# A change to a kernel

A Trainium2 kernel in raw Bass. Each change is traced through the code before it is run; then its result is given, and at the end why.

## The inputs

The reference program's inputs, by name, type and shape:

~~~text
x: float32 [6250, 128]
src: int32 [200000]
dst: int32 [200000]
edge_attr_32: float32 [200000, 32]
L0_gnn_W1: float32 [128, 128]
L0_gnn_b1: float32 [128]
L0_gnn_W2: float32 [128, 128]
L0_gnn_b2: float32 [128]
L1_gnn_W1: float32 [160, 128]
L1_gnn_b1: float32 [128]
L1_gnn_W2: float32 [256, 128]
L1_gnn_b2: float32 [128]
~~~

## The kernel

This version passes the check below. Parts that the changes do not touch are left out, as marked.

~~~python
import itertools
from contextlib import ExitStack
import concourse.bass as bass
from concourse import mybir
F32 = mybir.dt.float32
F32R = mybir.dt.float32r
BF16 = mybir.dt.bfloat16
F16 = mybir.dt.float16
I32 = mybir.dt.int32
ALU = mybir.AluOpType
ACT = mybir.ActivationFunctionType
AX = mybir.AxisListType
P = 128
N = 6250
E = 200000
D = 128
DE = 32
GB = 4
NG = 13
NB = GB * NG
NP = NB * P
GN = GB * P
TC = 4
CE = TC * P
SLOTS = 8
# ... lines 26 to 56 left out
RANGES = 24
RT = 32
DT = RANGES * RT
ROW_WORDS = DE + 2
RANGE_ROWS = P * SB
PERM_ROWS = RANGES * RANGE_ROWS + DT * P
# ... lines 63 to 66 left out
UNIT_TILES = [4, 3] * 7
DU = len(UNIT_TILES)
LO_UNITS = 4
LO_PARTS = -(-DU // LO_UNITS)
LO_BLOCKS = sum(UNIT_TILES[:LO_UNITS])
LO_TURNED_AT = (7, DU + 10)
LO_LOADED_AT = ({DU - 4: (0, 1), DU - 2: (2,), DU: (3,)}, {2 * DU - 1: (0, 1), 2 * DU: (2,), 2 * DU + 1: (3,)})
FIRST_TURN = DT // (SLOTS * TC)
PAIRS = RANGES // 2
PAIR_UNITS = 2 * DU
PAIR_TURNS = 2
PAIR_CHUNKS = PAIR_TURNS * SLOTS
LAST_CHUNKS = (TURNS - FIRST_TURN) * SLOTS - (PAIRS - 1) * PAIR_CHUNKS
MESSAGE_CHUNKS = (PAIRS - 1) * PAIR_CHUNKS + LAST_CHUNKS
PAIR_STEPS = PAIR_UNITS + 2
# ... lines 82 to 87 stand in the diff
SPLITS = [tuple(half_visits[k:k + 2]) for k in range(0, len(half_visits), 2)] + [(k,) for n, k in WHOLE_RUNS for _ in range(n)]
SPLITS += (NW - len(SPLITS)) * [(1, 1)]
VISITS = [sum(k) for k in SPLITS]
KEYS_OF_VISIT = [KEYS // len(SPLITS[w]) for w in range(NW) for _ in range(VISITS[w])]
UNITS = -(-sum(VISITS) // UNIT)
# ... lines 93 to 108 left out
assert NP >= SB * P - 1 + P and TARGETS < SB * P and EP >= E and NCH % SLOTS == 0 and NT % (2 * HT) == 0
assert STRIPS % 2 == 1 and LAST_WIDTH % W == 0 and len(VISITS) == NW and KEYS <= 512 and SB == 12 * SEGS + 1 and STRIP % P == 0
assert SEG % BANKS == 0
assert DT % (SLOTS * TC) == 0 and LAST_CHUNKS % SLOTS == 0 and RANGES % 2 == 0 and DU % 2 == 0 and sum(UNIT_TILES) == SB and RT % 2 == 0
assert DT * P >= RANGE_ROWS
assert RANGES % 2 == 0 and LO_BLOCKS * P * 2 <= RT * ROW_WORDS * 4
assert all((b - a) * SB <= 512 for a, b in TILE_GROUPS) and RT * P < OWN_EDGE and RANGES % RANK_BATCH == 0
assert sum(PACED) + sum(PHASED) == RANGES and P % UNIT == 0
def build(nc, t, out):
    with ExitStack() as ctx:
# ... lines 119 to 135 left out
        ident, iota, partition, spare_row = consts[:, 0:P], consts[:, P:2 * P], consts[:, 2 * P:2 * P + 1], consts[:, 2 * P + 1:kept]
# ... lines 137 to 149 left out
        edge_w = sb("edge_w", [P, TC, D])
        upd_w = sb("upd_w", [P, 2, D])
        bias_row = sb("bias_row", [P, D])
        agg = sb("agg", [P, NP])
        count = sb("count", [P, NB])
        degree = sb("degree", [P, NB])
        dinv = sb("dinv", [P, NB])
        inv_count = sb("inv_count", [P, NB])
        region_a = sb("region_a", [P, SB * STRIP])
        dst_rel = sb("dst_rel", [P, NT])
        with ExitStack() as overlaid:
            def beside(name, shape, dt=F32):
# ... lines 162 to 167 stand in the diff
            a = used[0]
            used[0] += columns
            assert used[0] <= SB * STRIP
            return region_a[:, a:a + columns].bitcast(dt)
        dst_i = carve(NT, I32)
        part_i = carve(NT, I32)
# ... lines 174 to 176 left out
        hot_hi = carve(HT * NB, BF16).rearrange("p (s t n) -> p s t n", s=2, t=HT)
        tile_min = carve(NT, I32)
        tile_max = carve(NT, I32)
        rows_i = carve(CQ * CE, I32)
# ... lines 181 to 186 left out
        h2 = region_a[:, SB * STRIP - NP:SB * STRIP]
        attr = carve(SLOTS * P).rearrange("p (s d) -> p s d", s=SLOTS)
        landed = [carve(SB * ROW_WORDS, I32).rearrange("p (b c) -> p b c", c=ROW_WORDS) for _ in range(2)]
        block_lo_i = carve(SB, I32)
# ... lines 191 to 193 left out
        message_rows = carve(NT - DT, I32)
        x_first = -(-(NP - SB * STRIP // 2) // P) * P
        assert used[0] <= SB * STRIP - NP and 0 < x_first < NP
        parts = region_b[:].bitcast(BF16).rearrange("p (h k d) -> p h k d", h=NB, k=PARTS)
        visit_edges = region_a[:, VB * 2 * P:VB * 4 * P].bitcast(I32).rearrange("p (v k e) -> p v k e", v=VB, k=2)
        node_tiles = region_b[:, 0:SB * P].rearrange("p (b e) -> p b e", b=SB)
        x1 = region_b[:, 0:NB * D].rearrange("p (b d) -> p b d", d=D)
        a = SB * P
        blank = region_b[:, a:a + SB * ROW_WORDS].bitcast(I32)
        a += SB * ROW_WORDS
        block_of_edge = region_b[:, a:a + DT // 2].bitcast(BF16)
        a += DT // 2
        edge_src = region_b[:, a:a + DT].bitcast(I32)
        a += DT
# ... lines 208 to 216 stand in the diff
        region_c = sb("region_c", [P, max(at_key + UNIT * KEYS, NB * D)])
        assert SB * 2 * D + WIDE_SLOTS * WIDE_BLOCKS * 2 * STRIP <= NB * PARTS * D // 2 + max(at_key + UNIT * KEYS, NB * D)
        visit_keys = region_c[:, 0:at_lo].bitcast(F16)
        visit_lo = region_c[:, at_lo:at_src].bitcast(BF16)
        hot_src = region_c[:, at_src:at_key].bitcast(BF16).rearrange("p (k s u) -> p k s u", k=2, u=UNIT)
# ... lines 222 to 232 left out
        messages_of = region_c[:, 0:NB * D].rearrange("p (b d) -> p b d", d=D)
        visit_plan = sb("visit_plan", [P, 2, VB], I32)
        visit_start = sb("visit_start", [P, VB], I32)
        visit_row = sb("visit_row", [P, VB], I32)
        starts = sb("starts", [P, 3, NB])
        starts_i = sb("starts_i", [NB, P], I32)
        ends_i = sb("ends_i", [SB, P], I32)
        per_node = sb("per_node", [SB, P])
        tile_of = sb("tile_of", [P, SB])
        tile_of_i = sb("tile_of_i", [P, SB], I32)
        below = sb("below", [P, SB])
        mixed_i = sb("mixed_i", [1, 1], I32)
        mixed_f = sb("mixed_f", [1, 1])
        chunk_window = sb("chunk_window", [1, 3, NCH], I32)
        row_min = sb("row_min", [P, CQ * TC], I32)
        row_max = sb("row_max", [P, CQ * TC], I32)
        found = sb("found", [P, 4])
        judged = sb("judged", [1, 4])
        flag = sb("flag", [1, 1], I32)
        idx = sb("idx", [P, 2, HALF * TC], I32)
        slot_of_edge = sb("slot_of_edge", [P, DT], I32)
        rows_or_lows = sb("rows_or_lows", [P, max(2 * RT * ROW_WORDS + P * UNIT, SB * P // 2)], I32)
# ... lines 255 to 261 left out
        range_base = sb("range_base", [P, RANGES + 1], I32)
        range_width = sb("range_width", [P, RANGES], I32)
        range_over = sb("range_over", [P, 2, RANGES])
        range_bad = sb("range_bad", [P, 1])
        rows = sb("rows", [P, SLOTS, TC * D])
        onehot = sb("onehot", [P, 2, TC, CW])
        onehot_x = sb("onehot_x", [P, TC, P])
        iota_x = sb("iota_x", [P, P])
# ... lines 270 to 275 stand in the diff
        rstd = sb("rstd", [P, 2, GB])
        eps = sb("eps", [P, 1])
        root = sb("root", [P, NB])
        atleast1 = iota_x[:, 0:NB]
# ... lines 280 to 289 left out
        rest = [onehot_x[:], onehot[:].rearrange("p k t n -> p (k t n)").rearrange("p (b d) -> p b d", d=D)]
        ps_sum = [ps("ps_sum0", [P, 512]), ps("ps_sum1", [P, 512])]
        ps_extra = ps("ps_extra", [P, 512])
# ... lines 293 to 295 left out
        ps_turn = ps("ps_turn", [P, 512])
        ps_node = ps("ps_node", [P, 512])
        ps_feat = ps("ps_feat", [P, 512])
        turn_bank, node_bank, own_bank = [ps_turn, ps_pre[0]], [ps_node, ps_pre[1]], [ps_feat, ps_extra]
        count_banks = [ps_pre[0], ps_pre[1], ps_turn, ps_extra]
# ... lines 301 to 338 left out
        G = {k: sem(f"node_{k}") for k in (
            "stats", "moments", "std", "normed", "turned", "sums", "back", "x1",
            "feat", "products", "tab", "biased", "own_turned", "own", "part", "rest", "h2")}
# ... lines 342 to 356 left out
        def gather_sems(name, every=True, apart=HALF):
            gathered = [sem(f"gathered_{s}_{name}") for s in range(SLOTS // apart)]
            return {"every": every, "apart": apart, "gathered": gathered} | {k: sem(f"{k}_{name}") for k in (
                "idx_a", "idx_b", "onehot", "summed", "added") + every * ("x_onehot", "x_summed", "x_added")}
        full_passes = [gather_sems(f"full_{n}") for n in range(2)]
        msg_pass = gather_sems("msg", True, 1)
        attr_loaded = [sem("attr_loaded_a"), sem("attr_loaded_b")]
        pre_ready = sem("pre_ready")
        rows_added = sem("rows_added")
# ... lines 366 to 372 stand in the diff
        def parts_upto(n, groups):
            return (NG * PARTS + groups) if n else groups * PARTS
        def widened_upto(k, p, engine):
            return k * WIDENED_BY.count(engine) + WIDENED_BY[:p].count(engine)
# ... lines 377 to 388 left out
        def unit_tiles(u):
            first = sum(UNIT_TILES[:u])
            return first, UNIT_TILES[u]
# ... lines 392 to 395 left out
        def mixed_of(engine):
            engine.wait_ge(edges_read, 1)
            return engine.value_load(mixed_i[0:1, 0:1], min_val=0, max_val=1)
# ... lines 399 to 430 left out
        def _(sp):
# ... lines 432 to 473 left out
            def load_attributes(turn, h):
                sp.dma_start(attr[:, h * HALF:(h + 1) * HALF],
                             t["attr_t"][:, bass.ds((turn + FIRST_TURN) * SLOTS + h * HALF, HALF)]).then_inc(attr_loaded[h], 16)
            def load_mixed():
                def load_pair(k, turns, last):
                    for i in range(turns):
                        for h in range(2):
                            sp.wait_ge(rows_added, k * PAIR_CHUNKS + (i * SLOTS + HALF * h + HALF + 2))
                            load_attributes(k * PAIR_TURNS + (i + 1), h)
                            if (i, h) == (1, 0) and not last:
                                sp.wait_ge(B["prepared"], k * 2 + 1)
                                sp.sem_inc(held["sp"], 1)
                                sp.wait_ge(B["staged"], k * PAIR_UNITS + DU)
                                load_blocks(k + 1, 0)
                    if not last:
                        sp.wait_ge(B["prepared"], k * 2 + 2)
                        sp.sem_inc(held["sp"], 1)
                        sp.wait_ge(B["staged"], k * PAIR_UNITS + PAIR_UNITS)
                        load_blocks(k + 1, 1)
                for j in range(2):
                    sp.wait_ge(scattered[j], RANGES // 2 * RT * 16)
# ... lines 495 to 497 left out
            def load_edges(e, messages=False):
# ... lines 499 to 503 left out
                with sp.Fori(0, TURNS) as i:
                    for h in range(2):
                        if messages:
                            sp.wait_ge(e["added"], i * SLOTS + HALF * (h + 1))
# ... lines 508 to 510 left out
                    for h in range(2):
                        for s in range(h * HALF, (h + 1) * HALF, e["apart"]):
                            sp.wait_ge(e["gathered"][s // e["apart"]], (i + 1) * (16 * TC * e["apart"]))
# ... lines 514 to 575 left out
        def _(pool):
            def gather_turn(e, n, i):
                for h in range(2):
                    pool.wait_ge(e["idx_" + "ab"[h]], i * 16 + 16)
                    for k in range(HALF * TC):
                        s, j = h * HALF + k // TC, k % TC
                        if j == 0:
                            pool.wait_ge(e["added"], i * SLOTS + s + 1)
# ... lines 584 to 591 left out
            def gather_messages():
                e = msg_pass
                pool.wait_ge(message_inputs_loaded, 16 * (TC + 1))
                for c in range(MESSAGE_CHUNKS):
                    s = c % SLOTS
                    for j in range(TC):
                        if j == 0:
                            pool.wait_ge(e["added"], c + 1)
# ... lines 600 to 637 left out
            with pool.If(mixed < 1):
                tiles = t["dst_rows"].rearrange("r q (t e) -> (r q t) e", e=P)
                for q, blocks in enumerate(SEARCHES):
                    pool.wait_ge(tiles_found, q + 1)
                    for b in blocks:
                        nc.gpsimd.indirect_dma_start(
                            node_tiles[:, b].bitcast(I32), None, tiles,
                            bass.IndirectOffsetOnAxis(ap=tile_of_i[:, b:b + 1], axis=0)).then_inc(node_tiles_gathered[q // 3], 16)
            pool.wait_ge(starts_moved, 16)
            for b in range(VB):
                nc.gpsimd.indirect_dma_start(
                    visit_start[:, b:b + 1], None, starts_dram,
                    bass.IndirectOffsetOnAxis(ap=visit_plan[:, 0, b:b + 1], axis=0)).then_inc(starts_gathered, 16)
            pool.wait_ge(visit_rows_ready, 1)
            for b in range(VB):
                nc.gpsimd.indirect_dma_start(
                    visit_edges[:, b].rearrange("p k e -> p (k e)"), None, t["edge_rows"],
                    bass.IndirectOffsetOnAxis(ap=visit_row[:, b:b + 1], axis=0)).then_inc(visits_gathered, 16)
            pool.wait_ge(blanked, 16 * (RANGES + 1))
            def full(n):
# ... lines 658 to 660 left out
                if n:
                    pool.wait_ge(G["rest"], NG * PARTS)
                gather(full_passes[n], n)
            ranges = iter(range(RANGES))
            for n in range(3):
# ... lines 666 to 674 left out
                if n == 1:
                    beside = [next(ranges) for _ in range(PACED[1])]
# ... lines 677 to 689 left out
        def _(pe):
            mm = nc.tensor.matmul
# ... lines 692 to 694 left out
            with pe.If(mixed > 0):
# ... lines 696 to 707 left out
                mm(ps_turn[:, 0:NB], above, count[:], start=True, stop=True).then_inc(counted, 1)
                mm(ps_feat[:, 0:NB], ones[:], count[:], start=True, stop=True).then_inc(counted, 1)
            rank_banks = [ps_pre[0], ps_pre[1], ps_turn, ps_feat]
            def sum_ranks(r):
                pe.wait_ge(rank_hot, r + 1)
                for c, (t0, t1) in enumerate(TILE_GROUPS):
# ... lines 714 to 717 left out
                    mm(out_cols, minus_upto[:], tile_first(block_hot[r % 2])[:, t0:t1], start=False, stop=True).then_inc(rank_summed, 1)
# ... lines 719 to 721 left out
            nc.tensor.transpose(ps_sum[0][0:NB, 0:P], starts[:, 0], ident).then_inc(starts_turned, 1)
            for r in range(RANKS_BEFORE_STARTS, RANKS_BEFORE_STARTS + 2):
                sum_ranks(r)
            with pe.If(mixed < 1):
                pe.wait_ge(per_node_ready, 1)
                nc.tensor.transpose(ps_sum[1][:, 0:SB], per_node[:], ident[0:SB, 0:SB]).then_inc(starts_turned, 1)
# ... lines 728 to 733 left out
            def node_phase(n):
# ... lines 735 to 766 left out
                for g in range(NG):
# ... lines 768 to 770 left out
                    if n == 2 and g == FIRST_LOWS_AT[1]:
                        pe.wait_ge(B["prepared"], 1)
                        mm(ps_sum[0][0:SB, 0:P], block_lo[0][:, 0:SB], ident_bf[:], start=True, stop=True).then_inc(B["lo_turned"], 1)
# ... lines 774 to 779 left out
            def sum_chunk(e, i, s, lhs):
# ... lines 781 to 791 left out
                pe.wait_ge(e["added"], c + 7)
# ... lines 793 to 795 left out
                last.then_inc(e["summed"], 1)
            def edge_turn(e, i, messages=False):
                def before(s):
                    if not messages and s % e["apart"] == 0:
                        pe.wait_ge(e["gathered"][s // e["apart"]], (i + 1) * (16 * TC * e["apart"]))
                    if messages:
# ... lines 802 to 804 left out
                        mm(ps_pre[s % 2][:], attr[:, s], edge_w[:].rearrange("p j d -> p (j d)"), start=True, stop=True).then_inc(pre_ready, 1)
# ... lines 806 to 848 left out
            def shared(n):
                pe.wait_ge(G["part"], parts_upto(n, NG))
                if n:
                    pe.wait_ge(G["rest"], NG * PARTS)
# ... lines 853 to 877 left out
            def full(n):
                pe.sem_inc(full_passes[n]["summed"], 2)
# ... lines 880 to 892 left out
            mm(ps_turn[0:1, 0:P], found[:, 0:1], ident, start=True, stop=True).then_inc(flag_ready, 1)
            mm(ps_extra[0:1, 0:1], found[:, 3:4], ones[:, 0:1], start=True, stop=True).then_inc(flag_ready, 1)
            pe.wait_ge(flag_ready, 4)
            flagged = pe.value_load(flag[0:1, 0:1], min_val=0, max_val=1)
# ... lines 897 to 903 left out
            def messages_mixed():
                e = msg_pass
                banks = [ps_node, ps_feat, ps_sum[1]]
                pe.sem_inc(e["summed"], 2)
                pe.sem_inc(B["pre"], 2)
                pe.sem_inc(B["summed"], 2)
                def products_of(k, c):
                    pe.wait_ge(rows_added, k * PAIR_CHUNKS + c + 2)
                    if c % HALF == 0:
                        pe.wait_ge(attr_loaded[c % SLOTS // HALF], (k * PAIR_TURNS + c // SLOTS) * 16 + 16)
                    for q in range(2):
                        for half in range(2):
                            part = slice(half * P // 2, (half + 1) * P // 2)
                            last = mm(pre_halves[:, half, q], attr[part, (c + q) % SLOTS],
                                      edge_w[part, half * 2:half * 2 + 2].rearrange("p j d -> p (j d)"), start=True, stop=True)
                    last.then_inc(pre_ready, 2)
                def sums_of(k, c):
                    pe.wait_ge(msgs_ready, k * PAIR_CHUNKS + c + 1)
                    pe.wait_ge(e["added"], k * PAIR_CHUNKS + c + SLOTS)
                    pe.wait_ge(e["onehot"], k * PAIR_CHUNKS + c + 1)
                    for j in range(TC):
                        last = mm(ps_sum[0][:, 0:CW], rows[:, c % SLOTS, j * D:(j + 1) * D], onehot[:, c % 2, j, 0:CW],
                                  start=(j == 0), stop=(j == TC - 1))
# ... lines 927 to 932 stand in the diff
                    n = unit_tiles(u % DU)[1]
                    pe.wait_ge(B["staged"], k * PAIR_UNITS + u + 1)
                    nc.tensor.transpose(banks[u % 3][0:n * DE, 0:P], unit_attr[u % 2][:, 0:n * DE], ident
                                        ).then_inc(B["turned"], 1)
                def block_products(k, u):
                    b0, n = unit_tiles(u % DU)
                    pe.wait_ge(B["attr"], k * PAIR_UNITS + u + 1)
                    mm(banks[u % 3][:, 0:n * D], attr_turned[u % 2][0:n * DE, :], edge_w[0:n * DE, 0:n].rearrange("p j d -> p (j d)"),
                       start=True, stop=False, skip_group_check=True)
                    pe.wait_ge(B["source"], k * PAIR_UNITS + u + 2)
                    for j in range(n):
                        last = mm(banks[u % 3][:, j * D:(j + 1) * D], source_hot[u % 2][:, j * P:(j + 1) * P], messages_of[:, b0 + j],
                                  start=False, stop=(j == n - 1), skip_group_check=True)
# ... lines 946 to 959 stand in the diff
                        if c is not None and c % 2 == 0 and (not last or c + 2 < chunks):
                            products_of(k, c + 2)
                        if u < PAIR_UNITS:
                            turn_attr(k, u)
                        if c is not None:
# ... lines 965 to 970 stand in the diff
                            turn_lows(k, 1)
                        if u == LO_TURNED_AT[1] and not last:
                            turn_lows(k + 1, 0)
                pe.wait_ge(B["msgs"], 2)
                products_of(0, 0)
# ... lines 976 to 981 stand in the diff
            with pe.If(flagged < 1):
                messages_mixed()
            with pe.If(flagged > 0):
                pe.sem_inc(msg_pass["summed"], 2)
                with pe.Fori(0, TURNS) as i:
                    edge_turn(msg_pass, i, True)
            for g in range(NG):
                pe.wait_ge(fin["free"], max(g, 1))
                for b in range(GB):
                    mm(node_bank[g % 2][:, b * D:(b + 1) * D], h2[:, g * GN + b * P:g * GN + (b + 1) * P], upd_w[:, 0],
                       start=True, stop=True)
                for b in range(GB):
                    last = mm(own_bank[g % 2][:, b * D:(b + 1) * D], agg[:, g * GN + b * P:g * GN + (b + 1) * P], upd_w[:, 1],
# ... lines 995 to 997 left out
        def _(act):
# ... lines 999 to 1002 left out
            with act.If(mixed < 1):
                for b in range(SB):
                    if b:
                        act.wait_ge(searched, b)
                    nc.scalar.activation(searched_out, greatest, ACT.Sign, bias=minus_node[:, b:b + 1],
                                         accum_out=below[:, b:b + 1]).then_inc(searched, 1)
                for q, blocks in enumerate(SEARCHES):
                    act.wait_ge(node_tiles_gathered[q // 3], 16 * (len(blocks) if q == 3 else SEARCHES[2][-1] + 1))
                    for b in blocks:
                        nc.scalar.activation(node_tiles[:, b], node_tiles[:, b].bitcast(I32), ACT.Sign, bias=node_half[:, b:b + 1], scale=-1.0,
# ... lines 1013 to 1015 left out
            def store_lows(k, r, first=False):
# ... lines 1017 to 1019 left out
                nc.scalar.activation(lo_turned, ps_sum[0][0:SB, 0:P] if first else ps_turn[0:SB, 0:P], ACT.Copy).then_inc(B["lo_evicted"], 1)
                act.wait_ge(B["lo_evicted"], k * 2 + r + 2)
                act.dma_start(lo_dram[r].rearrange("(b e) -> b e", e=P), lo_turned).then_inc(B["lo_stored"], 16)
            def node_phase(n):
# ... lines 1024 to 1027 left out
                def features(g):
# ... lines 1029 to 1037 left out
                    if n == 2:
                        nc.scalar.activation(h2[:, g * GN:(g + 1) * GN], turn_bank[g % 2][:], ACT.Relu).then_inc(G["h2"], 1)
# ... lines 1040 to 1137 left out
            act.wait_ge(blanked, 16 * (RANGES + 1))
# ... lines 1139 to 1146 left out
            act.sem_inc(B["lo_evicted"], 1)
            node_phase(2)
            act.wait_ge(G["h2"], NG)
            def messages_mixed():
                banks = [ps_node, ps_feat, ps_sum[1]]
                act.sem_inc(B["msgs"], 2)
# ... lines 1153 to 1161 left out
                def message(k, c):
                    act.wait_ge(rows_added, k * PAIR_CHUNKS + c + 3)
                    nc.scalar.activation(rows[:, c % SLOTS], rows[:, c % SLOTS], ACT.Relu).then_inc(msgs_ready, 1)
                def stage_attr(k, u):
                    b0, n = unit_tiles(u % DU)
                    if u % DU == 0:
                        act.wait_ge(B[f"landed_{u // DU}"], k * 16 + 16)
                    nc.scalar.activation(unit_attr[u % 2][:, 0:n * DE].rearrange("p (b c) -> p b c", c=DE),
                                         landed[u // DU][:, b0:b0 + n, 0:DE].bitcast(F32), ACT.Copy).then_inc(B["staged"], 1)
                def take_attr(k, u):
                    n = unit_tiles(u % DU)[1]
                    act.wait_ge(B["turned"], k * PAIR_UNITS + u + 1)
                    act.wait_ge(B["pre"], k * PAIR_UNITS + u + 1)
                    nc.scalar.activation(attr_turned[u % 2][0:n * DE, :], banks[u % 3][0:n * DE, 0:P], ACT.Copy
                                         ).then_inc(B["attr"], 1)
                def block_message(k, u):
# ... lines 1178 to 1184 stand in the diff
                        if c is not None and (not last or c + 1 < chunks):
                            message(k, c + 1)
                        if u + 1 < PAIR_UNITS:
                            stage_attr(k, u + 1)
                        elif u + 1 == PAIR_UNITS and not last:
                            stage_attr(k + 1, 0)
                        if u < PAIR_UNITS:
                            take_attr(k, u)
                        if 1 <= u <= PAIR_UNITS:
# ... lines 1194 to 1196 left out
                        for i in LO_LOADED_AT[0].get(u, ()):
                            load_lows(k, 1, i, k * PAIR_UNITS + (min(LO_UNITS * (i + 1), DU) + 1))
                        if u == LO_TURNED_AT[1] + 1 and not last:
                            store_lows(k + 1, 0)
                        for i in LO_LOADED_AT[1].get(u, ()):
                            if not last:
                                load_lows(k + 1, 0, i, k * PAIR_UNITS + (DU + min(LO_UNITS * (i + 1), DU) + 1))
                stage_attr(0, 0)
                act.wait_ge(scattered[0], RANGES // 2 * RT * 16)
                load_lows(0, 0, 0)
                act.wait_ge(scattered[1], RANGES // 2 * RT * 16)
                for i in range(1, LO_PARTS):
                    load_lows(0, 0, i)
                message(0, 0)
                with act.Fori(0, PAIRS - 1) as k:
# ... lines 1212 to 1218 stand in the diff
                    for s in range(SLOTS):
                        act.wait_ge(rows_added, i * SLOTS + s + 3)
                        nc.scalar.activation(rows[:, s], rows[:, s], ACT.Relu).then_inc(msgs_ready, 1)
                act.wait_ge(e["added"], SLOTS + NCH)
            with act.If(flagged < 1):
# ... lines 1224 to 1227 left out
        def _(dve):
            v = nc.vector
            steps = [0]
            def link(ins):
                steps[0] += 1
                ins.then_inc(dve_did, 1)
                dve.wait_ge(dve_did, steps[0])
# ... lines 1235 to 1248 left out
            v.tensor_reduce(row_min[0:CR, :], row, AX.X, ALU.min)
            link(v.tensor_reduce(row_max[0:CR, :], row, AX.X, ALU.max))
            dve.drain()
# ... lines 1252 to 1267 left out
            dve.drain()
# ... lines 1269 to 1273 left out
            def take_ranks(r):
                n = len(TILE_GROUPS)
                at = r % RANK_BATCH * RT
                for c, (t0, t1) in enumerate(TILE_GROUPS):
                    dve.wait_ge(rank_summed, r * n + c + 1)
                    v.tensor_reduce(slot_f[0][:, at + t0:at + t1],
                                    [ps_pre[0], ps_pre[1], ps_turn, ps_feat][c][:, 0:(t1 - t0) * SB].rearrange("p (t b) -> p t b", b=SB),
                                    AX.X, ALU.max).then_inc(rank_taken, 1)
# ... lines 1282 to 1336 left out
            with dve.If(mixed > 0):
                v.tensor_single_scalar(part_i, dst_i, P - 1, ALU.bitwise_and)
                dve.drain()
                v.tensor_copy(dst_lo, part_i)
                dve.drain()
                v.tensor_single_scalar(part_i, dst_i, 7, ALU.arith_shift_right)
                dve.drain()
# ... lines 1344 to 1354 left out
                dve.drain()
# ... lines 1356 to 1358 left out
                dve.drain()
                v.tensor_tensor_scan(starts[:, 2], starts[:, 1], starts[:, 1], 0.0, ALU.add, ALU.bypass)
                dve.drain()
                v.tensor_tensor(starts[:, 2], starts[:, 2], starts[:, 1], ALU.subtract)
                dve.drain()
                v.tensor_tensor(starts[:, 0], starts[:, 2], ps_turn[:, 0:NB], ALU.add).then_inc(starts_ready, 1)
                dve.drain()
                hist_steps = steps[0]
                rank_edges(range(RANKS_BEFORE_STARTS))
            with dve.Else():
                steps[0] = hist_steps
                for q, blocks in enumerate(SEARCHES):
# ... lines 1371 to 1373 left out
                    dve.drain()
                    v.tensor_scalar(tile_of[:, at], tile_of[:, at], float(NT - 1), None, ALU.min)
                    dve.drain()
                    v.tensor_copy(tile_of_i[:, at], tile_of[:, at])
                    dve.drain()
# ... lines 1379 to 1382 left out
                dve.drain()
# ... lines 1384 to 1387 left out
            v.tensor_copy(starts_i[:], ps_sum[0][0:NB, 0:P]).then_inc(starts_int, 1)
            rank_edges(range(RANKS_BEFORE_STARTS, RANKS_BEFORE_STARTS + 2))
            with dve.If(mixed < 1):
                dve.wait_ge(starts_int, 1)
                dve.wait_ge(starts_moved, 32)
                v.tensor_tensor(per_node[:], ends_i[:], starts_i[0:SB, :], ALU.subtract).then_inc(per_node_ready, 1)
# ... lines 1394 to 1396 left out
            with dve.If(mixed < 1):
                dve.wait_ge(starts_turned, 2)
                v.tensor_copy(count[:, 0:SB], ps_sum[1][:, 0:SB])
                dve.drain()
# ... lines 1401 to 1435 left out
            def prepare(k, r):
# ... lines 1437 to 1440 left out
                dve.drain()
                v.tensor_copy(block_lo[r][:, 0:SB], block_lo_i)
                dve.drain()
                dve.sem_inc(B["prepared"], 1)
            def node_phase(n):
# ... lines 1446 to 1477 left out
                def rests(g):
                    k = group(n, g)
                    if n:
                        blocks = blocks_of(g)
                        dve.wait_ge(G["part"], parts_upto(n, g + 1))
                        v.tensor_tensor(halves[:, blocks, 1], tab[g % 2][:, 0:blocks.stop - blocks.start], halves[:, blocks, 0].bitcast(F32),
                                        ALU.subtract).then_inc(G["rest"], 1)
                        return
                    for j in range(PARTS - 1):
                        if k:
                            dve.wait_ge(G["part"], (k - 1) * PARTS + j + 2)
                        if j:
                            dve.wait_ge(G["rest"], k * (PARTS - 1) + 1)
                        whole = rest[0] if j else tab[g % 2]
                        v.tensor_tensor(rest[j], whole, upper(whole), ALU.subtract).then_inc(G["rest"], 1)
# ... lines 1493 to 1524 left out
            def edge_turn(e, i, messages=False):
# ... lines 1526 to 1535 left out
                def add(s):
                    c = i * SLOTS + s
                    at = i * SLOTS + s
                    if e["every"]:
                        more = dve.value_load(chunk_window[0:1, 1, bass.ds(at, 1)], min_val=0, max_val=NP // CW)
                        with dve.If(more > 0):
                            a = dve.value_load(chunk_window[0:1, 2, bass.ds(at, 1)], min_val=0, max_val=NCH * (NP // CW))
                            v.tensor_copy(iota_x[:], iota)
                            dve.drain()
                            with dve.Fori(0, more) as k:
                                v.tensor_scalar(iota_x[:], iota_x[:], float(CW), None, ALU.add)
                                dve.drain()
# ... lines 1548 to 1552 left out
                                v.tensor_tensor(w, w, ps_extra[:, 0:CW], ALU.add).then_inc(e["x_added"], 1)
                                dve.drain()
                    dve.wait_ge(e["summed"], c + 3)
                    dve.wait_ge(e["added"], c + SLOTS)
                    w = agg[:, bass.ds(bases[s], CW)]
                    v.tensor_tensor(w, w, ps_sum[s % 2][:, 0:CW], ALU.add).then_inc(e["added"], 1)
# ... lines 1559 to 1567 left out
            def start_pass(e):
                dve.sem_inc(e["added"], SLOTS)
# ... lines 1570 to 1583 left out
            def add_applied(k):
                dve.wait_ge(consumed, k * len(PIECES) + len(pieces_of(k)))
                if k == 0:
                    last, whole = (bass.ds(strip * STRIP, n) for strip, n in zip(APPLIED[0], (LAST_WIDTH, STRIP)))
                    v.tensor_tensor(agg[:, last], agg[:, last], ps_node[:, 0:LAST_WIDTH], ALU.add)
                    v.tensor_tensor(agg[:, whole], agg[:, whole], ps_node[:, STRIP:2 * STRIP], ALU.add).then_inc(strip_added[0], 1)
                    dve.drain()
# ... lines 1591 to 1596 left out
            def add_bank(strip, buf, width):
# ... lines 1598 to 1600 left out
                dve.drain()
            def shared(n):
# ... lines 1603 to 1624 left out
                dve.drain()
            def full(n):
# ... lines 1627 to 1634 left out
                dve.drain()
# ... lines 1636 to 1666 left out
            for b in range(VB):
                dve.wait_ge(visits_turned, b + 1)
                v.tensor_copy(visit_lo[:, b * P:(b + 1) * P], ps_sum[b % 2][:, 0:P])
                v.tensor_scalar(visit_keys[:, b * P:(b + 1) * P], ps_sum[b % 2][:, P:2 * P], 1024.0, -1024.0, ALU.min, ALU.max).then_inc(visits_copied, 1)
# ... lines 1671 to 1683 left out
            dve.drain()
            dve.sem_inc(G["sums"], 1)
            dve.sem_inc(dense_done, 2)
            dve.wait_ge(x_loaded, 48)
            node_phase(2)
            dve.wait_ge(G["tab"], 3 * NG)
# ... lines 1690 to 1695 stand in the diff
                def hot(k, c):
                    v.tensor_tensor(onehot[:, c % 2, :, 0:CW], iota[:, None, 0:CW].to_broadcast([P, TC, CW]),
                                    dst_rel[:, bass.ds((k * PAIR_CHUNKS + (FIRST_TURN * SLOTS + c)) * TC, TC)
                                            ].unsqueeze(2).to_broadcast([P, TC, CW]), ALU.is_equal).then_inc(e["onehot"], 1)
                def add(k, c, base):
                    dve.wait_ge(e["summed"], k * PAIR_CHUNKS + c + 3)
# ... lines 1702 to 1714 stand in the diff
                    i = u % DU // LO_UNITS
                    dve.wait_ge(B[f"lo_loaded_{i % 2}"], (k * 2 + u // DU) * 32 + (i // 2 * 16 + 16))
                    dve.wait_ge(B["pre"], k * PAIR_UNITS + u + 1)
                    v.tensor_scalar(source_hot[u % 2][:, 0:n], lows, partition, None, ALU.is_equal).then_inc(B["source"], 1)
# ... lines 1719 to 1725 stand in the diff
                    dve.wait_ge(pre_ready, k * PAIR_CHUNKS + (c // 2 * 2 + 2))
                    dve.wait_ge(e["gathered"][c % SLOTS], (k * PAIR_TURNS + c // SLOTS + 1) * (16 * TC))
# ... lines 1728 to 1740 stand in the diff
                            target(k, u - 1)
                        if c is not None:
                            if c % SLOTS == 0:
                                _, bases = nc.values_load_multi_w_load_instructions(
# ... lines 1745 to 1751 stand in the diff
                            prepare(k, 1)
# ... lines 1753 to 1765 stand in the diff
                messages_mixed()
            with dve.If(flagged > 0):
                start_pass(msg_pass)
                with dve.Fori(0, TURNS) as i:
                    edge_turn(msg_pass, i, True)
                dve.wait_ge(msg_pass["added"], NCH + SLOTS)
# ... lines 1772 to 1788 left out
def kernel(**inputs):
# ... lines 1790 to 1793 left out
    x = np.zeros((NP, D), np.float32)
# ... lines 1795 to 1812 left out
    constants = np.concatenate([np.eye(P), np.tile(np.arange(P), (P, 1)), np.arange(P)[:, None],
                                RANGES * RANGE_ROWS + np.arange(P * RT).reshape(P, RT), np.tile(np.arange(KEYS), (P, 1)),
# ... lines 1815 to 1834 left out
~~~

## The check

Each version is built for the chip and then run in the instruction-level simulator with its race detector on. The run must end, and the outputs must be finite and agree with the reference within bounds. A version can fail by a data race, a semaphore race, a deadlock, NaN or inf, wrong values, a read of memory that it has not written, or a refusal by the build. The simulator fills memory that was never written with NaN and refuses most reads of bytes that still belong to an earlier tile. The race detector takes semaphore waits and drains, with what follows from them, as order. Queue order serves between TensorE's matmuls and transposes, except in the row-tile case below; on another engine it does not order a compute instruction's write after an earlier compute instruction's read, whatever the distance. It also counts as data races, when nothing orders them, two engines on one PSUM bank and 32-partition quadrant, reads included; two matmuls from different row tiles of one tiling mode into one bank and quadrant; and two Pool instructions in which different Q7 cores both read or both write the same 16 partitions, the cores being counted from each operand's start partition. A wait on an engine's compute instruction covers its earlier compute instructions. Most reads of SBUF or PSUM bytes last written under another tensor's name are refused, padding included.

## Change 1, to the kernel above

~~~diff
--- before.py
+++ after.py
@@ -82,6 +82,7 @@
 PREPARED_AT = (5, DU + 8)
 PACED = (16, 6)
 PHASED = (1, 1, 0)
+TURNED_SUMS_AT = 2
 FIRST_LOWS_AT = (4, 7, 9)
 KEYS = W * SB
 half_visits = list(FIRST_HALVES) + [k for n, k in HALF_RUNS for _ in range(n)]
@@ -162,6 +163,10 @@
                 return overlaid.enter_context(nc.sbuf_tensor(name, shape, dt))
             halves = beside("table_halves", [P, SB, 2, D], F32R)
             wide = beside("wide_counts", [P, WIDE_SLOTS, WIDE_BLOCKS, 2, STRIP], F32R)
+        with ExitStack() as overlaid:
+            beside("x1_place", [P, NB * D])
+            msg_parts = beside("msg_parts", [P, 2, TC, 2, D], F32R)
+            target_hot = beside("target_hot", [P, 2, TC, P], F32R)
         region_b = sb("region_b", [P, NB * PARTS * D // 2])
         used = [0]
         def carve(columns, dt=F32):
@@ -208,9 +213,6 @@
         slot_f = [region_b[:, a + j * RANK_BATCH * RT:a + (j + 1) * RANK_BATCH * RT] for j in range(3)]
         assert a + 3 * RANK_BATCH * RT <= NB * PARTS * D // 2
         a = NB * D
-        source_hot = [region_b[:, a + j * 512:a + (j + 1) * 512] for j in range(2)]
-        target_hot = [region_b[:, a + (2 + j) * 512:a + (3 + j) * 512] for j in range(2)]
-        block_msgs = [region_b[:, a + (4 + j) * 512:a + (5 + j) * 512] for j in range(2)]
         attr_turned = [region_b[:, a + 6 * 512 + j * P:a + 6 * 512 + (j + 1) * P] for j in range(2)]
         assert a + 6 * 512 + 2 * P <= NB * PARTS * D // 2
         at_lo, at_src, at_key = VB * P // 2, VB * P, VB * P + P * UNIT
@@ -270,6 +272,9 @@
         iota_key = sb("iota_key", [P, KEYS, SIDE], F16)
         iota_units = sb("iota_units", [P, P, UNIT], BF16)
         zero_bf = sb("zero_bf", [P, P], BF16)
+        source_hot = [iota_units[:].rearrange("p n u -> p (n u)").bitcast(F32), slot_of_edge[:, 0:512].bitcast(F32)]
+        range_sums = onehot_x[:, 0]
+        base_before = below[0:1, 0:RANGES + 1].bitcast(I32)
         stats = sb("stats", [P, GB, 6])
         moments = sb("moments", [P, 2, GB, 2])
         std = sb("std", [P, 2, GB])
@@ -366,7 +371,7 @@
         msgs_ready = sem("msgs_ready")
         B = {k: sem(f"block_{k}") for k in ("landed_0", "landed_1", "staged", "prepared", "turned", "lo_turned", "lo_evicted", "lo_stored", "lo_loaded_0",
                                             "lo_loaded_1", "attr", "source", "pre",
-                                            "msgs", "target", "summed", "added")}
+                                            "msgs", "rest", "target", "summed", "folded", "sums_turned", "added")}
         fin = {k: sem(f"fin_{k}") for k in ("multiplied", "free", "out", "stored_0", "stored_1", "steps")}
         block = ctx.enter_context(nc.Block())
         N_LOADS = 9
@@ -927,6 +932,7 @@
                     last.then_inc(e["summed"], 1)
                 def turn_lows(k, r):
                     pe.wait_ge(B["prepared"], k * 2 + r + 1)
+                    pe.wait_ge(B["added"], k * 2 + r + 1)
                     pe.wait_ge(B["lo_evicted"], k * 2 + r + 1)
                     mm(ps_turn[0:SB, 0:P], block_lo[r][:, 0:SB], ident_bf[:], start=True, stop=True).then_inc(B["lo_turned"], 1)
                 def turn_attr(k, u):
@@ -946,14 +952,19 @@
                     last.then_inc(B["pre"], 1)
                 def block_sums(k, u):
                     n = unit_tiles(u % DU)[1]
-                    pe.wait_ge(B["msgs"], k * PAIR_UNITS + u + 3)
+                    pe.wait_ge(B["rest"], k * PAIR_UNITS + u + 1)
                     pe.wait_ge(B["target"], k * PAIR_UNITS + u + 1)
                     if u % DU == 0:
-                        pe.wait_ge(B["added"], k * 2 + u // DU + 1)
+                        pe.wait_ge(B["folded"], k * 2 + u // DU + 1)
                     for j in range(n):
-                        last = mm(ps_extra[:, 0:P], block_msgs[u % 2][:, j * D:(j + 1) * D], target_hot[u % 2][:, j * P:(j + 1) * P],
+                        last = mm(ps_extra[:, 0:2 * D], target_hot[:, u % 2, j], msg_parts[:, u % 2, j].rearrange("p h d -> p (h d)"),
                                   start=(u % DU == 0 and j == 0), stop=(u % DU == DU - 1 and j == n - 1))
                     last.then_inc(B["summed"], 1)
+                def turn_sums(k, before):
+                    pe.wait_ge(B["folded"], k * 2 + before + 1)
+                    pe.wait_ge(B["added"], k * 2 + before + 1)
+                    pe.wait_ge(B["lo_evicted"], k * 2 + before + 2)
+                    nc.tensor.transpose(ps_turn[:, 0:P], range_sums, ident).then_inc(B["sums_turned"], 1)
                 def pair_of(k, chunks, last):
                     for u in range(PAIR_STEPS):
                         c = chunk_of(u, chunks)
@@ -965,6 +976,10 @@
                             sums_of(k, c)
                         if 1 <= u <= PAIR_UNITS:
                             block_products(k, u - 1)
+                        if u == TURNED_SUMS_AT:
+                            turn_sums(k, 0)
+                        if u == DU + TURNED_SUMS_AT:
+                            turn_sums(k, 1)
                         if 2 <= u:
                             block_sums(k, u - 2)
                         if u == LO_TURNED_AT[0]:
@@ -976,6 +991,7 @@
                 with pe.Fori(0, PAIRS - 1) as k:
                     pair_of(k, PAIR_CHUNKS, False)
                 pair_of(PAIRS - 1, LAST_CHUNKS, True)
+                turn_sums(PAIRS, 0)
             node_phase(2)
             pe.wait_ge(B["lo_evicted"], 2)
             pe.wait_ge(message_inputs_loaded, 16 * (TC + 1))
@@ -1178,7 +1194,8 @@
                     n = unit_tiles(u % DU)[1]
                     act.wait_ge(B["pre"], k * PAIR_UNITS + u + 3)
                     act.wait_ge(B["summed"], k * PAIR_UNITS + u + 1)
-                    nc.scalar.activation(block_msgs[u % 2][:, 0:n * D], banks[u % 3][:, 0:n * D], ACT.Relu).then_inc(B["msgs"], 1)
+                    nc.scalar.activation(msg_parts[:, u % 2, 0:n, 0], banks[u % 3][:, 0:n * D].rearrange("p (j d) -> p j d", d=D), ACT.Relu
+                                         ).then_inc(B["msgs"], 1)
                 def pair_of(k, chunks, last):
                     for u in range(PAIR_STEPS):
                         c = chunk_of(u, chunks)
@@ -1212,7 +1229,7 @@
                     pair_of(k, PAIR_CHUNKS, False)
                 pair_of(PAIRS - 1, LAST_CHUNKS, True)
                 act.wait_ge(msg_pass["added"], SLOTS + MESSAGE_CHUNKS)
-                act.wait_ge(B["added"], RANGES + 1)
+                act.wait_ge(B["added"], RANGES + 2)
             def messages_full():
                 e = msg_pass
                 with act.Fori(0, TURNS) as i:
@@ -1690,6 +1707,10 @@
             dve.wait_ge(agg_cleared, NG)
             def messages_mixed():
                 e = msg_pass
+                banks = [ps_node, ps_feat, ps_sum[1]]
+                v.memset(base_before[:, 0:1], 0)
+                link(v.tensor_copy(base_before[:, 1:], range_base[0:1, 0:RANGES]))
+                v.memset(range_sums, 0.0).then_inc(B["folded"], 1)
                 dve.sem_inc(e["added"], SLOTS)
                 dve.sem_inc(B["source"], 1)
                 dve.sem_inc(B["added"], 1)
@@ -1702,13 +1723,23 @@
                     dve.wait_ge(e["added"], k * PAIR_CHUNKS + c + SLOTS)
                     w = agg[:, bass.ds(base, CW)]
                     v.tensor_tensor(w, w, ps_sum[0][:, 0:CW], ALU.add).then_inc(e["added"], 1)
-                def add_range(k, r, chunks_added):
-                    base = dve.value_load(range_base[0:1, bass.ds(k * 2 + r, 1)], min_val=0, max_val=NP - P)
+                def fold(k, r):
                     dve.wait_ge(B["summed"], k * PAIR_UNITS + ((r + 1) * DU + 2))
-                    dve.wait_ge(e["added"], k * PAIR_CHUNKS + (SLOTS + chunks_added))
+                    dve.wait_ge(B["sums_turned"], k * 2 + r + 1)
+                    v.tensor_reduce(range_sums, ps_extra[:, 0:2 * D].rearrange("p (h d) -> p d h", h=2), AX.X, ALU.add).then_inc(B["folded"], 1)
+                def add_range(k, before):
+                    base = dve.value_load(base_before[0:1, bass.ds(k * 2 + before, 1)], min_val=0, max_val=NP - P)
+                    dve.drain()
+                    dve.wait_ge(B["sums_turned"], k * 2 + before + 1)
                     w = agg[:, bass.ds(base, P)]
-                    v.tensor_tensor(w, w, ps_extra[:, 0:P], ALU.add).then_inc(B["added"], 1)
+                    v.tensor_tensor(w, w, ps_turn[:, 0:P], ALU.add).then_inc(B["added"], 1)
                     dve.drain()
+                def rest_of(k, u):
+                    n = unit_tiles(u % DU)[1]
+                    dve.wait_ge(B["msgs"], k * PAIR_UNITS + u + 3)
+                    v.scalar_tensor_tensor(out=msg_parts[:, u % 2, 0:n, 1], in0=banks[u % 3][:, 0:n * D].rearrange("p (j d) -> p j d", d=D),
+                                           scalar=0.0, in1=msg_parts[:, u % 2, 0:n, 0].bitcast(F32), op0=ALU.max, op1=ALU.subtract
+                                           ).then_inc(B["rest"], 1)
                 def source(k, u):
                     first, n = (a * P for a in unit_tiles(u % DU))
                     lows = spread_lo[:, first:first + n]
@@ -1719,7 +1750,7 @@
                 def target(k, u):
                     b0, n = unit_tiles(u % DU)
                     dve.wait_ge(B["summed"], k * PAIR_UNITS + u + 1)
-                    v.tensor_tensor(target_hot[u % 2][:, 0:n * P].rearrange("p (j n) -> p j n", n=P),
+                    v.tensor_tensor(target_hot[:, u % 2, 0:n],
                                     iota[:, None, :].to_broadcast([P, n, P]),
                                     block_dst[u // DU][:, b0:b0 + n].unsqueeze(2).to_broadcast([P, n, P]), ALU.is_equal).then_inc(B["target"], 1)
                 def products_in(k, c):
@@ -1728,13 +1759,18 @@
                     halves = rows[:, c % SLOTS].rearrange("p (k c) -> p k c", k=2)
                     v.tensor_tensor(halves, halves, pre_halves[:, :, c % 2], ALU.add).then_inc(rows_added, 1)
                 def pair_of(k, chunks, last):
-                    added = 0
                     for u in range(PAIR_STEPS):
                         c = chunk_of(u, chunks)
                         if u == DU + 2:
-                            add_range(k, 0, added)
+                            fold(k, 0)
                         if u < PAIR_UNITS:
                             source(k, u)
+                        if 2 <= u:
+                            rest_of(k, u - 2)
+                        if u == TURNED_SUMS_AT + 1:
+                            add_range(k, 0)
+                        if u == DU + TURNED_SUMS_AT + 1:
+                            add_range(k, 1)
                         if c is not None and (not last or c + 1 < chunks):
                             hot(k, c + 1)
                         if 1 <= u <= PAIR_UNITS:
@@ -1745,7 +1781,6 @@
                                     chunk_window[0:1, 0, bass.ds(k * PAIR_CHUNKS + (FIRST_TURN * SLOTS + c), SLOTS)],
                                     engines=[mybir.EngineType.DVE], min_val=0, max_val=NP - P)
                             add(k, c, bases[c % SLOTS])
-                            added = c + 1
                             if not last or c + 2 < chunks:
                                 products_in(k, c + 2)
                         if u == PREPARED_AT[0]:
@@ -1753,13 +1788,14 @@
                         if u == PREPARED_AT[1] and not last:
                             dve.wait_ge(B["target"], k * PAIR_UNITS + DU)
                             prepare(k + 1, 0)
-                    add_range(k, 1, added)
+                    fold(k, 1)
                 hot(0, 0)
                 products_in(0, 0)
                 products_in(0, 1)
                 with dve.Fori(0, PAIRS - 1) as k:
                     pair_of(k, PAIR_CHUNKS, False)
                 pair_of(PAIRS - 1, LAST_CHUNKS, True)
+                add_range(PAIRS, 0)
                 dve.wait_ge(e["added"], MESSAGE_CHUNKS + SLOTS)
             dve.sem_inc(rows_added, 2)
             with dve.If(flagged < 1):
~~~

### Trace

1. The diff, hunk by hunk.
- `TURNED_SUMS_AT = 2`: a step constant.
- A second `overlaid` stack: `x1_place` [P, NB*D], `msg_parts` [P,2,TC,2,D] and `target_hot` [P,2,TC,P], both F32R; then `region_b`.
- The old `source_hot`, `target_hot` and `block_msgs` views of `region_b` go.
- `source_hot` becomes `iota_units` and `slot_of_edge[:, 0:512]`; `range_sums = onehot_x[:, 0]`; `base_before` is row 0 of `below`.
- Semaphores `rest`, `folded`, `sums_turned` are added.
- PE: `turn_lows` gains a wait; `block_sums` swaps its operands and widens to 256 columns of `ps_extra`; `turn_sums` transposes into `ps_turn`.
- ACT: `block_message` writes `msg_parts[...,0]`; the final wait is `RANGES + 2`.
- DVE: `base_before` setup, `fold`, `add_range` from `ps_turn`, `rest_of`, and a new order of steps.

2. Space and names. NB=52, so `x1_place` covers 6656 words, the bytes under `x1 = region_b[:, 0:NB * D]` if `region_b` starts at the same address. `overlaid` is entered and closed before `region_b` is allocated, as the first stack does for `halves` and `wide`. `msg_parts` takes 2·4·2·128 = 2048 words and `target_hot` 2·4·128 = 1024 words, total 3072 = 6·512. They cover words 6656 to 9728, exactly the six removed 512-word pieces, and `attr_turned` starts at `a + 6 * 512`. No overlap, provided the stack order puts these at `region_b`'s base. Name: both tensors are written before being read. `msg_parts` 0 by ACT, 1 by DVE, `target_hot` by DVE, for `0:n`; each matmul reads `j < n`. Closed.

3. Is F32R legal? `target_hot` and `msg_parts` are both F32R as matmul operands. `msg_parts[...,0]` is written as F32R, rounded; the rest is max(x,0) minus that part. The exact 0/1 one-hot gives sums of both halves. `halves` already uses this form. The transposed product is out[m,n] = sum target_hot[p,m]·msg[p,n], that is [target, (h d)], 256 columns. `fold` views "p (h d) -> p d h" and adds over h: `range_sums` [target, D]. The transpose gives [D, target], matching `agg`'s layout w[:, base+target]. Values agree.

4. `source_hot` shapes. `iota_units` is [P, P, UNIT] BF16; UNIT is on an omitted line. `source_hot[u % 2][:, 0:n]` needs 512 float words, hence UNIT of at least 8. The assertion `P % UNIT == 0` does not settle it. Is `iota_units` still needed later? Its visible uses end with the visit stage; the full branch could not be checked from the printed lines. `slot_of_edge` is [P, DT] with DT=768, so 512 fit. Its readers are the scatter DMAs of the ranges. Does anything order the first write to `source_hot[1]` after them? `source(0,1)` waits `lo_loaded_0`, whose DMA is issued by ACT after `scattered[0]` and `scattered[1]`; `load_lows(0,0,0)` follows `scattered[0]` only. A `lo_loaded_0` wait for i=0 therefore gives `scattered[0]` alone. But `source(0,1)` also waits `pre ≥ 2`. B["pre"] starts at 2 by `pe.sem_inc(B["pre"], 2)`, so this gives little. Then does another line order `source(0,1)` after `scattered[1]`? DVE `products_in(0,0)` comes earlier; it waits `gathered`, from Pool `gather_messages`, which waits `message_inputs_loaded`. It also waits `pre_ready`, from `products_of(0,0)`, which needs `attr_loaded`. The SP's `load_mixed` opens `for j in range(2): sp.wait_ge(scattered[j], RANGES // 2 * RT * 16)` and then loads blocks; lines 495–497 are omitted. 

5. Following that: `source(0,0)` is DVE's first in the pair; `source(0,1)` comes at u=1. Between, if chunk 0 falls at u=0, lie `hot`, `add(0,0)`, which waits `summed ≥ c+3` and through PE `msgs_ready ≥ 1`. ACT's `message(0, 0)` stands after `act.wait_ge(scattered[1], ...)` and the lows loads, so `msgs_ready` 1 implies ACT passed that wait. `chunk_of` is not printed; if chunk 0 falls at u=0 this closes. Further, PE's `block_products(0,0)` at u=1 waits `attr`, from ACT after that wait. If the chunk falls later, `add(0,0)` comes after `source(0,1)` on DVE and gives it no order. `products_in(0,0)` precedes the pair and PE's `products_of(0,0)` needs data that SP loads. `c % 2 == 0` and two chunk steps in `PAIR_UNITS` of 28 leave 16 chunks over about 30 steps, so c is on some steps; u=0 being one of them is plausible. Also, index reads by Pool's DMAs: Pool issues all range scatters before `gather_messages`, whose `gathered` is waited by DVE.

6. `base_before`: `below` is [P, SB], SB odd as `12 * SEGS + 1`; GN·NG/128 = 52 blocks and N=6250 gives SB=49. RANGES+1 = 25 ≤ 49. `below` is read earlier by DVE's `tile_of` work, ACT wrote it with `searched`. The memset writes column 0, the copy columns 1 to 24, and `link` makes the copy complete with a wait. Does the `link` cover the memset? A wait on an engine's compute instruction covers its earlier compute instructions. `value_load` on row 0 then reads after. Memset and copy touch disjoint columns. `steps[0]` in `link` is a running count; `messages_mixed` sits inside `dve.If(flagged < 1)`, so in the other branch the count is not raised. Any later `link` in DVE after the If would wait for a too-high count only on the flagged>0 path. Whether the tail uses `link` is omitted (1772–1788); `fin["steps"]` suggests another counter there. On the mixed path the count agrees.

7. Counts. `folded`: memset gives 1, each fold adds 1. `added`: `sem_inc` 1, then `add_range(0,0)` adds the zero range at base 0, giving 2; total after PAIRS·2+1 adds is 1+25 = RANGES+2. ACT's final wait agrees. `turn_sums(k,0)` waits folded ≥ 2k+1 and added ≥ 2k+1, `lo_evicted ≥ 2k+2`. `lo_evicted` starts at 1 by ACT, then first `store_lows(0,0,True)` in node phase gives 2, so k=0 is met. `turn_sums(0,1)` at u=16: lo_evicted ≥ 3 needs `store_lows(0,1)`, turned at `LO_TURNED_AT[0]` = 7. folded ≥ 2 needs `fold(0,0)` at DVE u=16, which waits `summed ≥ 0+14+2` (initially 2): sums of units 0 to 13, PE u=15, before u=16. It also waits sums_turned ≥ 1, from u=2. Good. `turn_sums(1,0)` at u=2 of k=1: lo_evicted ≥ 4 needs store_lows(1,0), at u=25. Final `turn_sums(12,0)`: lo_evicted ≥ 26.

8. Test that last count. The lows evictions: base 1, first 1, then `store_lows(k,1)` for 12 pairs, 12, and `store_lows(k+1,0)` for 11 pairs, 11. Sum 25. The wait is `k * 2 + before + 2` = 24+0+2 = 26. Who gives the 26th? The last pair has `if u == LO_TURNED_AT[1] + 1 and not last`. PAIRS = RANGES//2 = 12, so the call is `turn_sums(PAIRS, 0)` with k=12. Checking `turn_sums(11,1)`: 22+1+2 = 25, reached by `store_lows(11,1)`. So 26 needs a further increment. Printed increments of `lo_evicted`: `act.sem_inc(B["lo_evicted"], 1)` and `store_lows`. Lines 1139–1145, 1194–1196, 1212–1218 include diff-shown ones; 1212–1218 show only waits.

9. Does the count start at 1? `store_lows` waits `lo_evicted ≥ k*2+r+2` after its own copy: for (0,0) that is 2, so base 1. `turn_lows(k,r)` waits `k*2+r+1`: for (0,1), 2, met by base plus the first. Consistent with base 1. A node-phase eviction is the (0,0) one. PE then waits `pe.wait_ge(B["lo_evicted"], 2)` after `node_phase(2)`, equally consistent. For a base of 2 that wait would order nothing. Left-out lines in ACT's tail that come after `messages_mixed` run behind its last wait, `added ≥ 26`, which itself needs the final `add_range`, hence `turn_sums(12,0)`. An increment there could not break the cycle.

10. Other engines: DVE `add_range(PAIRS, 0)` waits sums_turned ≥ 25 and would stand behind PE. `turn_lows` new wait `added ≥ k*2+r+1`: for (0,1) at u=7, 2, met by add_range(0,0) at u=3. For (1,0) at u=24, added ≥ 3, met by add_range at u=17. `ps_turn` use alternates safely.

11. Weighing: the slot_of_edge ordering is only possible, while step 8 is schedule-independent: PE waits for 26, printed increments reach 25, ACT waits on `added` 26 and DVE on `sums_turned` 25. The doubt is whether an omitted line raises `lo_evicted` once more at the last pair. The forecast is a hang at the final `turn_sums`.

Verdict before the run: it deadlocks (chance of passing: 14 in 100).

### Result

The version deadlocked.

~~~text
DeadlockException: Deadlock detected!
simulate(): machine quiescent with 7 timeline(s) still parked — deadlock:
  The program has branches, so an instruction said to be still to come may never run.
  Core 0: PE is stuck at I-21118 (Matmult, kernel.py:967): block_lo_evicted (Sem230) is 25 and must be >= 26. Everything found on this core that adds to it has run; ACT I-25783 (Activation, kernel.py:1036) is the last in program order.
  Core 0: PL is stuck at I-33712 (EventSemaphore): barrier_Pool_Activation_PE_DVE_SP_gather (Sem96) is 0 and must be >= 4. PE I-33705 (Drain, just after kernel.py:1010) would add 1, but comes 337 instructions after I-21118, where PE is stuck; 3 more instructions would add to it.
  Core 0: SP is stuck at I-472 (DMACopy, kernel.py:577): fin_out (Sem246) is 0 and must be >= 1. DVE I-33576 (TensorScalarPtr, kernel.py:1823) would add 1, but comes 305 instructions after I-34170, where DVE is stuck; 12 more instructions would add to it.
  Core 0: DVE is stuck at I-34170 (FusedRegOps, just before kernel.py:1735): block_sums_turned (Sem242) is 24 and must be >= 25. PE I-21118 (Matmult, kernel.py:967) would add 1, but PE is stuck at it.
  Core 0: ACT is stuck at I-25972 (UnconditionalBranch, just after kernel.py:1197): block_added (Sem243) is 25 and must be >= 26. DVE I-32778 (TensorTensor, kernel.py:1735) would add 1, but comes 1 instruction after I-34170, where DVE is stuck.
~~~

## Trying a fix

Step 8 found it: PE's Matmult at kernel.py:967 is `turn_sums(PAIRS, 0)`, wanting `block_lo_evicted` 26 over 25; ACT's 26 and DVE's 25 follow from it. No lows follow the last pair, so that call must count 25; its `folded` and `added` waits are reachable.

~~~diff
--- before.py
+++ after.py
@@ -961,8 +961,8 @@
                                   start=(u % DU == 0 and j == 0), stop=(u % DU == DU - 1 and j == n - 1))
                     last.then_inc(B["summed"], 1)
-                def turn_sums(k, before):
+                def turn_sums(k, before, evicted=2):
                     pe.wait_ge(B["folded"], k * 2 + before + 1)
                     pe.wait_ge(B["added"], k * 2 + before + 1)
-                    pe.wait_ge(B["lo_evicted"], k * 2 + before + 2)
+                    pe.wait_ge(B["lo_evicted"], k * 2 + before + evicted)
                     nc.tensor.transpose(ps_turn[:, 0:P], range_sums, ident).then_inc(B["sums_turned"], 1)
                 def pair_of(k, chunks, last):
@@ -992,5 +992,5 @@
                     pair_of(k, PAIR_CHUNKS, False)
                 pair_of(PAIRS - 1, LAST_CHUNKS, True)
-                turn_sums(PAIRS, 0)
+                turn_sums(PAIRS, 0, 1)
             node_phase(2)
             pe.wait_ge(B["lo_evicted"], 2)
~~~

The last call now waits for 25, the count after `store_lows(11, 1)`, so every read of lows in `ps_turn` is still covered; `added` at 25 covers DVE's previous read. The transpose then releases `add_range(PAIRS, 0)` and ACT's wait for 26. Calls inside the pairs are unchanged. The remaining risk is a fault in the final node stage or in the values, which the hang kept out of sight; the loop itself ran to its end. Chance of passing: 84 in 100.

The patched version passed the check.

The pass confirms that 25 is reachable and that no later fault showed in the simulator; the patched version was not run on a chip. The patch cures the fault and gives up nothing of the change: the last transpose still waits for every lows eviction, and the calls inside the pairs keep their counts. That 25 is the count after `store_lows(11, 1)` rests on a call in left-out lines. No other printed place needs mending.

## Why change 1 failed

The deciding rule is that a wait no remaining increment can meet never ends; it comes from the code and the message. The Trainium skill's page on debugging hangs lists unsatisfiable semaphore waits as a cause of hangs, so a chip would hang too (not run). Before the change PE's `messages_mixed` made no transpose after its last pair, and each wait on `lo_evicted` guarded a step for which an increment existed.

The trace in hindsight. Step 8 decided it. False in step 4: "Its visible uses end with the visit stage"; no use of `iota_units` is printed before the change. Also false in step 4, for the DMA that `source(0,1)` waits for: "issued by ACT after `scattered[0]` and `scattered[1]`"; `load_lows(0, 0, 0)` stands before the wait on `scattered[1]`, as the step's next clause says. False in step 8: "1212–1218 show only waits"; that span also shows `pair_of` calls, though no extra `lo_evicted` increment appears. Step 8's 12 evictions for r = 1, and the first one, rest on left-out lines; the message's 25 confirms the sum. Steps 4 and 5 guess at `chunk_of` and `UNIT`, and what they say of the readers of `slot_of_edge` and of where Pool issues the scatters rests on left-out lines. The patched version keeps the `slot_of_edge` and `iota_units` views, so its pass closes those doubts as far as the check goes.

To carry over. When a helper with a semaphore wait derived from the loop index is called once more after a loop whose last trip skips some increments, recount the total of those increments against the wait of that extra call.
